# A change to a kernel

A Trainium2 kernel in Tile. Each change is traced through the code before it is run; then its result is given, and at the end why.

## The inputs

From the reference program:

~~~python
kernel_name = 'mk_conv_attn_hybrid_d4_conv_nhwc128_9c205d'
~~~

The reference program's inputs, by name, type and shape:

~~~text
x: float32 [8, 56, 56, 128]
L0_conv_w_in: float32 [128, 128]
L0_conv_b_in: float32 [128]
L0_conv_dw_w: float32 [128, 1, 3, 3]
L0_conv_dw_b: float32 [128]
L0_conv_bn_g: float32 [128]
L0_conv_bn_b: float32 [128]
L0_conv_bn_m: float32 [128]
L0_conv_bn_v: float32 [128]
L0_conv_w_off: float32 [128, 72]
L0_conv_b_off: float32 [72]
L0_conv_w_msk: float32 [128, 36]
L0_conv_b_msk: float32 [36]
L0_conv_w_out: float32 [128, 128]
L0_conv_b_out: float32 [128]
L0_conv_ln1_g: float32 [128]
L0_conv_ln1_b: float32 [128]
L0_conv_w_fc1: float32 [128, 512]
L0_conv_b_fc1: float32 [512]
L0_conv_w_fc2: float32 [512, 128]
L0_conv_b_fc2: float32 [128]
L0_conv_ln2_g: float32 [128]
L0_conv_ln2_b: float32 [128]
L0_conv_gamma1: float32 [128]
L0_conv_gamma2: float32 [128]
L2_attn_W_k: float32 [128, 128]
L2_attn_W_q: float32 [128, 128]
L2_attn_W_v: float32 [128, 128]
L2_attn_W_o: float32 [128, 128]
L2_ffn_gate_w: float32 [64, 128]
L2_ffn_gate_b: float32 [64]
L2_ffn_weight1: float32 [64, 129, 512]
L2_ffn_weight2: float32 [64, 513, 128]
L3_attn_w_in: float32 [384, 128]
L3_attn_w_out: float32 [128, 128]
L3_attn_b_out: float32 [128]
L3_attn_ln_w: float32 [128]
L3_ffn_gate_w: float32 [64, 128]
L3_ffn_gate_b: float32 [64]
L3_ffn_weight1: float32 [64, 129, 512]
L3_ffn_weight2: float32 [64, 513, 128]
~~~

## The kernel

This version passes the check below. Parts that the changes do not touch are left out, as marked.

~~~python
from contextlib import ExitStack
import concourse.bass as bass
import concourse.tile as tile
from concourse import mybir
from concourse._compat import with_exitstack
from concourse.masks import make_identity
F32 = mybir.dt.float32
I32 = mybir.dt.int32
AF = mybir.ActivationFunctionType
ALU = mybir.AluOpType
AX = mybir.AxisListType
PSUM = bass.MemoryType.PSUM
DRAM = bass.MemoryType.DRAM
NB, IH, IW, C = 8, 56, 56, 128
S = IH * IW
T = 112
NT = S // T
GT = 4
NG = NT // GT
QC = GT * T
# ... lines 21 to 28 left out
PH, PX, NX = 7, 4, 14
SW = PX + 4
KP = (PH + 4) * SW
R4 = 4 * C
WB, WCOLS, WSTEP, WITER, WEPS = 64, NB * S * C // 64, 9, 5, 0.01
WHALF = WCOLS // 2
HD, DK = 8, 16
H3, D3 = 4, 32
E, HID, EG = 64, 512, 4
# ... lines 38 to 40 left out
TG, NTT = 4, NB * S // 128
QB, NJ = 512, S // 512
REST = S - NJ * QB
# ... lines 44 to 92 left out
def transpose_group(nc, k, ps, tag, dst, src, copy):
    p = ps.tile([128, GT, T], F32, tag=tag, name="p_tr")
    for i in range(GT):
        nc.tensor.transpose(p[:, i, :], src[:, i, :], k.ident[:T, :T])
    copy(dst, p.rearrange("p a b -> p (a b)"))
def conv_layer(tc, k, x, w, z):
    nc = tc.nc
    n_batch = x.shape[0]
    with ExitStack() as ctx:
        cp = ctx.enter_context(tc.tile_pool(name="l0c", bufs=1))
        dp = ctx.enter_context(tc.tile_pool(name="l0d", bufs=1, space=DRAM))
# ... lines 104 to 115 left out
        q.w1 = cp.tile([C, R4], F32, name="w1")
        nc.sync.dma_start(q.w1, w["w_fc1"])
        q.w2 = cp.tile([C, 4, C], F32, name="w2")
        nc.sync.dma_start(q.w2, w["w_fc2"].rearrange("(f p) c -> p f c", p=128))
        q.b1 = col(nc, cp, w["b_fc1"], "b1")
        q.b_out = col(nc, cp, w["b_out"], "b_out")
        q.b2 = col(nc, cp, w["b_fc2"], "b2")
# ... lines 123 to 133 left out
        with ExitStack() as pre:
            ip = pre.enter_context(tc.tile_pool(name="l0i", bufs=1))
# ... lines 136 to 175 left out
            hp = pre.enter_context(tc.tile_pool(name="l0h", bufs=2))
# ... lines 177 to 345 left out
def sample_near(tc, k, q, n_batch):
    nc = tc.nc
    with ExitStack() as ctx:
        bp = ctx.enter_context(tc.tile_pool(name="snb", bufs=1))
        op = ctx.enter_context(tc.tile_pool(name="sno", bufs=1))
        xp = ctx.enter_context(tc.tile_pool(name="snx", bufs=3))
        hp = ctx.enter_context(tc.tile_pool(name="snh", bufs=1))
        rp = ctx.enter_context(tc.tile_pool(name="snr", bufs=2))
        wp = ctx.enter_context(tc.tile_pool(name="snw", bufs=2))
        ps = ctx.enter_context(tc.tile_pool(name="sns", bufs=4, space=PSUM))
        pst = ctx.enter_context(tc.tile_pool(name="snt", bufs=2, space=PSUM))
        psp = ctx.enter_context(tc.tile_pool(name="snp", bufs=2, space=PSUM))
        WS = KP * GRP + SW * GRP - (PX - 1) * GRP
# ... lines 359 to 365 left out
        def weights(n):
            nc.gpsimd.memset(windows[:, :, :, : 5 * GRP], 0.0)
            for r0 in range(0, PH, 2):
# ... lines 369 to 392 left out
                for p in range(NP):
                    i, j = p // 3, p % 3
                    pr = rp.tile([T, 2 * PX, 3, 3 * GRP], F32, name="pr")[:, : n_r * PX]
# ... lines 396 to 405 left out
        def turn(t):
            first = t * WS - (t // PX * SW + t % PX) * GRP
# ... lines 408 to 411 left out
            copy = nc.vector.tensor_copy if t % 3 == 2 else nc.scalar.copy
# ... lines 413 to 438 left out
        def finish(n, r, xt, zt):
            p = ps.tile([C, QC], F32, tag="m", name="p_y")
            nc.tensor.matmul(
                p,
                q.w_out,
                smp[:, r * GT : (r + 1) * GT].rearrange("p t a -> p (t a)"),
                start=True,
                stop=True,
            )
            yT = wp.tile([C, QC], F32, name="yT")
            nc.scalar.activation(yT, p, AF.Identity, bias=q.b_out)
            yield from mlp(tc, k, q, wp, ps, n, r, yT, xt, zt)
# ... lines 451 to 454 left out
        drain([weights(0)])
# ... lines 456 to 529 left out
    nc.scalar.activation(mT, p, AF.Identity, bias=q.b2)
# ... lines 531 to 538 left out
def sample_any(tc, k, q, x, n):
    nc = tc.nc
    with ExitStack() as ctx:
        bp = ctx.enter_context(tc.tile_pool(name="sab", bufs=1))
        wp = ctx.enter_context(tc.tile_pool(name="saw", bufs=1))
        ps = ctx.enter_context(tc.tile_pool(name="sap", bufs=6, space=PSUM))
        idx = bp.tile([T, NT, GP], I32, name="idx")
        wt = bp.tile([T, NT, GP, 4], F32, name="wt4")
        with tc.tile_pool(name="sac", bufs=1) as tp:
            corner_table(tc, k, q, x, n, tp, ps)
        with tc.tile_pool(name="saa", bufs=1) as tp:
# ... lines 550 to 590 left out
def corner_table(tc, k, q, x, n, bp, ps):
# ... lines 592 to 596 left out
    xp = bp.tile([C, XPAD], F32, name="xp")
# ... lines 598 to 616 left out
    for i in range(PT):
# ... lines 618 to 631 left out
        src = p.rearrange("p c (g d) -> p g c d", g=GRP)
# ... lines 633 to 653 left out
    py = bp.tile([T, 1], F32, name="py")
# ... lines 655 to 683 left out
    at = bp.tile([T, 2, NT, GP], F32, name="at")
# ... lines 685 to 724 left out
def whiten_layer(tc, k, z, y):
    nc = tc.nc
    n_half = -(-WCOLS // WSTEP) // 2
    first = (0, -WHALF % WSTEP)
# ... lines 729 to 731 left out
    with ExitStack() as ctx:
        bp = ctx.enter_context(tc.tile_pool(name="l1b", bufs=1))
        wp = ctx.enter_context(tc.tile_pool(name="l1w", bufs=3))
        sp = ctx.enter_context(tc.tile_pool(name="l1s", bufs=2))
        ps = ctx.enter_context(tc.tile_pool(name="l1p", bufs=3, space=PSUM))
# ... lines 737 to 749 left out
        for h in range(2):
            rows = slice(h * WB, (h + 1) * WB)
# ... lines 752 to 813 left out
        for _ in range(WITER):
# ... lines 815 to 834 left out
        for c in range(0, WHALF, WC):
# ... lines 836 to 848 left out
            for h in range(2):
                k_, off = divmod(h * WHALF + c, IW * C)
# ... lines 851 to 857 left out
def load_tokens(nc, dst, src):
    nc.sync.dma_start(dst, src.rearrange("(t p) c -> p t c", p=T))
# ... lines 860 to 875 left out
def attention_keys(tc, k, w, yv, kT_out, va_out, low, bias, small, sels):
    nc = tc.nc
    n_b = yv.shape[0]
    with ExitStack() as ctx:
        cp = ctx.enter_context(tc.tile_pool(name="akc", bufs=1))
        zero = cp.tile([128, S], F32, name="zero")
        nc.gpsimd.memset(zero, 0.0)
        for sel in sels:
            rows = sel.rearrange("(r s) o -> r (s o)", s=S)
            for a in range(0, n_b * E, 128):
                nc.scalar.dma_start(rows[a : a + 128], zero)
        bp = ctx.enter_context(tc.tile_pool(name="akb", bufs=2))
        ps = ctx.enter_context(tc.tile_pool(name="akp", bufs=6, space=PSUM))
        vas = []
        for i in range(2):
            va = cp.tile([128, 2, KT, 4, 32], F32, name=f"va{i}")
# ... lines 892 to 897 left out
        for n in range(n_b):
# ... lines 899 to 914 left out
            kT = bp.tile([128, 2, S], F32, name="kT", bufs=1)
# ... lines 916 to 931 left out
            va = vas[n % 2]
# ... lines 933 to 963 left out
        nc.vector.tensor_scalar(bias, low, 1.0, None, ALU.subtract)
# ... lines 965 to 969 left out
def first_rows(nc, pool):
    first = pool.tile([128, 2], F32, name="first")
    nc.gpsimd.memset(first[:E, :1], 0.0)
    nc.gpsimd.memset(first[E:, :1], float(S))
    nc.gpsimd.iota(
        first[:, 1:],
        pattern=[[0, 1]],
        base=0,
        channel_multiplier=S,
# ... lines 979 to 993 stand in the diff
    yield "any"
    idx = wp.tile([128, 8], mybir.dt.uint32, name="idx")
    nc.vector.max_index(idx, best, pr)
    ntop = wp.tile([128, 1], F32, name="ntop")
    nc.vector.tensor_scalar(ntop, best[:, :1], -1.0, None, ALU.mult)
    for _ in range(pause):
        yield "any"
    tots = wp.tile([128, parts], F32, name="tots")
    for i in range(parts):
        some = pr[:, i * n : (i + 1) * n]
        nc.scalar.activation(
            some, some, AF.Exp, bias=ntop, accum_out=tots[:, i : i + 1]
        )
        if pause:
            yield "any"
    vals = wp.tile([128, 8], F32, name="vals")
    nc.scalar.activation(vals, best, AF.Exp, bias=ntop)
    at = wp.tile([128, 2, 8], F32, name="at")
# ... lines 1012 to 1036 left out
        for _ in range(min(pause, 2)):
# ... lines 1038 to 1056 left out
    for _ in range(1 + pause):
# ... lines 1058 to 1060 left out
    for j in range(8):
# ... lines 1062 to 1069 left out
        if pause and j % 2:
            yield "any"
    nc.vector.tensor_reduce(pool, got.rearrange("p j c -> p c j"), AX.X, ALU.add)
    if pause:
        yield "any"
# ... lines 1075 to 1077 left out
    nc.vector.tensor_copy(x_out, p)
    if not pause:
        yield from spread_values()
# ... lines 1081 to 1098 stand in the diff
        psa = ctx.enter_context(tc.tile_pool(name="ata", bufs=1, space=PSUM))
# ... lines 1100 to 1105 stand in the diff
        for g in range(2):
            for j in range(4):
                a = 64 * g + DK * j
                nc.sync.dma_start(wo[32 * j : 32 * j + DK, g], w.wo[a : a + DK])
# ... lines 1110 to 1136 stand in the diff
                va.rearrange("p t j d -> p (t j d)"),
                va_in[n, g, :, c * QB : c * QB + tiles * 128],
            )
            keys[n, g, c] = kT, va
        def key_tile(n, g, t, j):
            kT = keys[n, g, t // 4][0]
            m = min(128, S - 128 * t)
            a = t % 4 * 128
            return kT[32 * j : 32 * j + 32, a : a + m]
# ... lines 1146 to 1148 left out
        def scores(b, i):
            kind, ts = b.steps[i]
            q = keys[b.n, b.g, b.j][0]
            width = q.shape[1]
            m = min(128, S - 128 * ts[0])
            ss = [pss.tile([128, 2, QB], F32, tag="s", name="p_s") for _ in range(2)]
            for u, t in enumerate(ts):
                for j in range(4):
# ... lines 1157 to 1159 left out
                        q[32 * j : 32 * j + 32],
                        start=True,
                        stop=True,
# ... lines 1163 to 1174 stand in the diff
                return
# ... lines 1176 to 1182 stand in the diff
                nc.vector.transpose(
                    x[:, :, a, 2 * h : 2 * h + 2].rearrange("p q h b f -> p (h b) q f"),
                    e.rearrange("p h (b q f) -> p (h b) q f", b=4, q=4),
# ... lines 1186 to 1192 stand in the diff
                if {u, v} == {2, 3}:
                    nc.gpsimd.tensor_copy(dst, src)
                else:
                    nc.sync.dma_start(dst, src)
            for u in range(4):
                r = slice(32 * u, 32 * u + 32)
                nc.gpsimd.tensor_copy(into[r, u], x[r, u])
        def weighted(b, i, av):
            kind, ts = b.steps[i]
            es = exps.pop((b, i))
            width = keys[b.n, b.g, b.j][0].shape[1]
            m = min(128, S - 128 * ts[0])
            for u, t in enumerate(ts):
                for j in range(4):
                    nc.tensor.matmul(
# ... lines 1208 to 1211 left out
                        stop=(i == len(b.steps) - 1 and u == len(ts) - 1),
                    )
        def transposed_sums(b, i):
            yt = turned.pop((b, i))
            p = psm.tile([128, QB], F32, tag="a", name="p_t")
            for c in range(4):
                if c == 2:
                    yield
                for j in range(4):
                    nc.tensor.matmul(
                        p[32 * j : 32 * j + 32, : QB // 2],
                        value_tile(b.n, b.g, 4 * b.j + c, j),
                        yt[:, :, :, j, c].rearrange("p q a f -> p a q f"),
                        start=(c == 0),
                        stop=(c == 3),
                    )
            add(b, i // 2, p[:, : QB // 2], [i % 2])
        def add(b, c, p, halves):
            if (b.n, b.g, c) not in accs:
                accs[b.n, b.g, c] = ap.tile([128, QB], F32, name="acc"), set()
            acc, begun = accs[b.n, b.g, c]
            some = begun & set(halves)
            assert some in (set(), set(halves))
            to = acc[:, halves[0] * (QB // 2) : (halves[-1] + 1) * (QB // 2)]
            if some:
                nc.vector.tensor_tensor(to, to, p, ALU.add)
            else:
                nc.vector.tensor_copy(to, p)
# ... lines 1240 to 1248 stand in the diff
                rows = slice(c * QB, c * QB + width)
# ... lines 1250 to 1256 stand in the diff
                nc.vector.transpose(x.rearrange("p b d -> p (b d)"), acc)
                r = wp.tile([128, QB // 32], F32, name="r")[:, : width // 32]
                nc.vector.reciprocal(r, x[:, :, DK])
# ... lines 1260 to 1266 left out
                yield "any"
                yield "any"
                yield "pe"
                p = psm.tile([128, 4, C], F32, tag="a", name="p_o")[:m, :nt]
                for i in range(nt):
                    nc.tensor.matmul(
                        p[:, i], acc[:, i * m : (i + 1) * m], wo[:, g], start=True, stop=True
                    )
                nc.vector.tensor_tensor(tg, tg, p, ALU.add)
# ... lines 1276 to 1282 stand in the diff
                st = wp.tile([128, 4, 6], F32, name="st")
                mv = wp.tile([128, 4, 2], F32, name="mv")
                for i in range(nt):
                    nc.vector.bn_stats(st[:m, i], tg[:, i])
# ... lines 1287 to 1291 left out
                yield "any"
                yield "any"
                yield "any"
# ... lines 1295 to 1297 left out
                yield "any"
                xn = wp.tile([128, 4, C], F32, tag="xn", name="xn")[:m, :nt]
                for i in range(nt):
                    nc.scalar.activation(
                        xn[:, i],
                        tg[:, i],
                        AF.Identity,
                        bias=ms[:, i : i + 1],
                        scale=rs[:, i : i + 1],
                    )
                yield "any"
                yield "pe"
                p = psm.tile([128, QB], F32, tag="a", name="p_xt")[:, :width]
# ... lines 1311 to 1314 left out
                xT = wp.tile([C, QB], F32, name="xT")[:, :width]
                nc.scalar.copy(xT, p)
                yield "any"
                yield "pe"
                e = slice(E * h, E * h + E)
# ... lines 1320 to 1333 stand in the diff
                return False
            used = wants[0] == "pe"
            try:
                wants[0] = next(later[0])
            except StopIteration:
                later.pop(0)
                wants[0] = "any"
            return used
        def ready(at):
            return pend and at - pend[0][0] >= LAG
        line = [(b, i) for b in steps for i in range(len(b.steps))]
        for c in (0, NJ, 1, 2):
            load(0, 0, c)
# ... lines 1347 to 1352 stand in the diff
            if in_part in (4, 8, 12):
                load(b.n, b.g, 3 + in_part // 4 - 1)
            if in_part in (64, 70, 76, 82) and (b.n, b.g) != parts[-1]:
                nxt = parts[parts.index((b.n, b.g)) + 1]
                load(*nxt, (0, NJ, 1, 2)[(in_part - 64) // 6])
# ... lines 1358 to 1360 left out
            want = later and wants[0] == "pe"
            if half:
                next(half.pop(), None)
                turn_taken = True
                go_on(False)
            elif ready(at) and not (turn_taken and want):
                half.append(transposed_sums(*pend.pop(0)[1]))
                next(half[0])
                go_on(False)
            else:
                turn_taken = False
                go_on(True)
            if i == 0:
                av = psa.tile([128, QB], F32, tag="av", name="av")
            weighted(b, i, av)
# ... lines 1376 to 1389 stand in the diff
            if ends and ends[0][0] <= at and not any(
# ... lines 1391 to 1431 stand in the diff
        nc.tensor.transpose(
            p[:, i].rearrange("p j d -> p (j d)"),
            av_sb[:, i * T : (i + 1) * T],
# ... lines 1435 to 1438 left out
    nc.vector.tensor_tensor(
        att[:, c * GT : (c + 1) * GT, 64 * g : 64 * g + 64].rearrange(
            "p i (j d) -> p i j d", j=4
        ),
        p[:, :, :, :DK],
# ... lines 1444 to 1450 stand in the diff
        wp = ctx.enter_context(tc.tile_pool(name="anw", bufs=3))
        pss = ctx.enter_context(tc.tile_pool(name="ans", bufs=2, space=PSUM))
        psa = ctx.enter_context(tc.tile_pool(name="ana", bufs=2, space=PSUM))
        psm = ctx.enter_context(tc.tile_pool(name="anm", bufs=2, space=PSUM))
        kT = bp.tile([128, S], F32, name="kT")
# ... lines 1456 to 1462 stand in the diff
        nc.gpsimd.memset(top, 0.0)
        n = S // 8
        for t in range(NT):
            for j in range(4):
                rows = slice(32 * j, 32 * j + DK)
                for c in range(4):
                    p = pss.tile([T, 2, 512], F32, tag="s", name="p_max")
                    for u in range(2):
                        a = (2 * c + u) * n
                        nc.tensor.matmul(
                            p[:, u, :n],
                            qT[rows, t * T : (t + 1) * T],
                            kT[rows, a : a + n],
# ... lines 1476 to 1498 left out
        for c in range(NG):
            av = psa.tile([128, QC], F32, tag="av", name="av")
            for t, m in key_tiles():
                for jj in range(2):
                    s = pss.tile([128, 2, 512], F32, tag="s", name="p_s")
                    for u in range(2):
                        rows = slice(32 * (2 * jj + u), 32 * (2 * jj + u) + 32)
# ... lines 1506 to 1528 left out
    nc.vector.tensor_reduce(top, pr, AX.X, ALU.max, negate=True)
    tot = wp.tile([E, 1], F32, name="tot")
    nc.scalar.activation(pr, pr, AF.Exp, bias=top, accum_out=tot)
# ... lines 1532 to 1537 left out
def route(tc, k, t_sb, gate_w, gate_b, pool_out, sel_out):
    nc = tc.nc
    with ExitStack() as ctx:
        bp = ctx.enter_context(tc.tile_pool(name="rtb", bufs=1))
        wp = ctx.enter_context(tc.tile_pool(name="rtw", bufs=2))
        ps = ctx.enter_context(tc.tile_pool(name="rtp", bufs=4, space=PSUM))
        ps1 = ctx.enter_context(tc.tile_pool(name="rtp1", bufs=1, space=PSUM))
        xn = bp.tile([T, NT, C], F32, name="xn")
        xT = bp.tile([C, S], F32, name="xT")
        norm_and_transpose(nc, k, wp, ps, "m", t_sb, xn, xT)
        pr = bp.tile([E, S], F32, name="pr")
        for c in range(NG):
            cols = slice(c * QC, (c + 1) * QC)
            p = ps.tile([E, QC], F32, tag="m", name="p_g")
            nc.tensor.matmul(p, gate_w, xT[:, cols], start=True, stop=True)
            nc.vector.tensor_scalar(pr[:, cols], p, gate_b, None, ALU.add)
        sel = bp.tile([E, S], F32, name="sel")
        select_tokens(nc, wp, pr, sel)
        nc.sync.dma_start(sel_out, sel)
        acc = ps1.tile([C, E], F32, name="acc")
        for g in range(NG):
            p = ps.tile([T, GT, E], F32, tag="m", name="p_sel")
            for i in range(GT):
                t = g * GT + i
                nc.tensor.transpose(
                    p[:, i], sel[:, t * T : (t + 1) * T], k.ident[:E, :E]
                )
            sT = wp.tile([T, GT, E], F32, name="sT")
            nc.scalar.copy(sT, p)
            for i in range(GT):
                t = g * GT + i
                nc.tensor.matmul(
                    acc, xn[:, t], sT[:, i], start=(t == 0), stop=(t == NT - 1)
                )
        out = wp.tile([C, E], F32, name="pooled")
        nc.vector.tensor_copy(out, acc)
        nc.sync.dma_start(pool_out, out)
def spread(tc, t_sb, sel_in, out_in):
    nc = tc.nc
    with ExitStack() as ctx:
        bp = ctx.enter_context(tc.tile_pool(name="spb", bufs=1))
        ps = ctx.enter_context(tc.tile_pool(name="spp", bufs=3, space=PSUM))
# ... lines 1580 to 1583 left out
        for g in range(NG):
# ... lines 1585 to 1590 left out
            tiles = slice(g * GT, (g + 1) * GT)
# ... lines 1592 to 1595 left out
        bp = ctx.enter_context(tc.tile_pool(name="lcb", bufs=1))
        wp = ctx.enter_context(tc.tile_pool(name="lcw", bufs=3))
        ps = ctx.enter_context(tc.tile_pool(name="lcp", bufs=4, space=PSUM))
# ... lines 1599 to 1633 left out
def context_weights(tc, k, w, pool, ctx_in, max_in):
    nc = tc.nc
    n_b = ctx_in.shape[0]
    cw = pool.tile([C, C], F32, name="cw")
    with ExitStack() as ctx:
        bp = ctx.enter_context(tc.tile_pool(name="cwb", bufs=1))
        ps = ctx.enter_context(tc.tile_pool(name="cwp", bufs=1, space=PSUM))
        parts = bp.tile([C, n_b, C + 1], F32, name="parts")
# ... lines 1642 to 1647 left out
        nc.scalar.activation(tops, tops, AF.Exp, bias=top)
# ... lines 1649 to 1671 left out
def linear_attention(tc, k, w, cw, t_sb, xT_in):
    nc = tc.nc
    G = GT * H3
    with ExitStack() as ctx:
        bp = ctx.enter_context(tc.tile_pool(name="lab", bufs=1))
        wp = ctx.enter_context(tc.tile_pool(name="law", bufs=3))
        ps = ctx.enter_context(tc.tile_pool(name="lap", bufs=6, space=PSUM))
# ... lines 1679 to 1681 left out
        for g in range(NG):
# ... lines 1683 to 1700 left out
            qT = wp.tile([C, QC], F32, name="qT")
# ... lines 1702 to 1720 left out
def pieces(lo, n):
    out = []
    while n:
        b, at = divmod(lo, S)
        m = min(n, S - at)
        out.append((b, at, m))
        lo, n = lo + m, n - m
    return out
def staggered(gens):
    flight = []
    for g in gens:
        flight.append(g)
        advance(flight, len(flight))
    while flight:
        advance(flight, len(flight))
# ... lines 1736 to 1761 stand in the diff
        for g in gs:
            self.fetch1(g)
            self.fetch2(g)
def expert_layer(tc, k, weights, x, out, between=None):
    nc = tc.nc
    n_b = out.shape[0]
    n_g = E // EG
    with ExitStack() as ctx:
        ctx.enter_context(tc.manual_schedule(engines=None))
        cp = ctx.enter_context(tc.tile_pool(name="elc", bufs=1))
        hp = ctx.enter_context(tc.tile_pool(name="elh", bufs=3))
        ps = ctx.enter_context(tc.tile_pool(name="elp", bufs=2, space=PSUM))
        o_all = cp.tile([128, n_g, C], F32, name="o_all")
        hs, hTs = {}, {}
        b1s, b2s = {}, {}
        def biases(g):
            es = slice(g * EG, g * EG + EG)
            b1s[g] = hp.tile([EG, HID], F32, name="b1")
            nc.scalar.dma_start(b1s[g], weights.weight1[es, C, :])
# ... lines 1781 to 1787 stand in the diff
                nc.tensor.matmul(p[r], x[:, g * EG + i], w1[:, i], start=True, stop=False)
            nc.tensor.matmul(p, k.rows4, b1, start=False, stop=True)
            hs[g] = hp.tile([128, HID], F32, name="h")
            nc.scalar.activation(hs[g], p, AF.Gelu)
        def turned(g):
            h = hs.pop(g)
            p = ps.tile([128, 4, 128], F32, tag="t", name="p_ht")
            for f in range(4):
                nc.tensor.transpose(p[:, f], h[:, f * 128 : (f + 1) * 128], k.ident)
# ... lines 1797 to 1803 stand in the diff
                for i in range(EG):
                    r = slice(32 * i, 32 * i + 32)
                    nc.tensor.matmul(
                        p[r], hT[:, f, r], w2[:, i, f], start=(f == 0), stop=False
                    )
            nc.tensor.matmul(p, k.rows4, b2, start=False, stop=True)
# ... lines 1810 to 1812 left out
        for i in range(n_g + 2):
            if i < n_g:
                hidden(i)
                if i + 2 < n_g:
                    weights.fetch1(i + 2)
# ... lines 1818 to 1820 left out
            if i > 1:
                result(i - 2)
                if i < n_g:
                    weights.fetch2(i)
# ... lines 1825 to 1837 left out
def spread_group(nc, pool, p, g, sel_in, oe):
    at = 0
# ... lines 1840 to 1843 left out
    for b, a, m in runs:
        rows = slice(E * (b % 2), E * (b % 2) + E)
# ... lines 1846 to 1848 left out
    for i in range(TG):
        b = (g * TG + i) * 128 // S
        rows = slice(E * (b % 2), E * (b % 2) + E) if len(runs) == 1 else slice(0, 2 * E)
# ... lines 1852 to 1870 left out
def bounded_sums(tc, k, w, t, sel_in, oe_in, qT_out, total):
    nc = tc.nc
    with ExitStack() as ctx:
        bp = ctx.enter_context(tc.tile_pool(name="bsb", bufs=1))
        sp = ctx.enter_context(tc.tile_pool(name="bss", bufs=3))
        wp = ctx.enter_context(tc.tile_pool(name="bsw", bufs=3))
        ps = ctx.enter_context(tc.tile_pool(name="bsp", bufs=3, space=PSUM))
# ... lines 1878 to 1886 left out
        def group(g):
            tg = t[:, g * TG : (g + 1) * TG]
# ... lines 1889 to 1947 left out
            qT = wp.tile([C, TG * 128], F32, name="qT", bufs=2)
# ... lines 1949 to 1955 left out
        bp = ctx.enter_context(tc.tile_pool(name="owb", bufs=1))
        ps = ctx.enter_context(tc.tile_pool(name="owp", bufs=1, space=PSUM))
# ... lines 1958 to 1987 left out
):
    nc = tc.nc
    gate_w, gate_b = gate
    HT = 2 * S // 128
    with ExitStack() as ctx:
        bp = ctx.enter_context(tc.tile_pool(name="orb", bufs=1))
        sp = ctx.enter_context(tc.tile_pool(name="ors", bufs=1))
        pp = ctx.enter_context(tc.tile_pool(name="orr", bufs=2))
        wp = ctx.enter_context(tc.tile_pool(name="orw", bufs=3))
        ps = ctx.enter_context(tc.tile_pool(name="orp", bufs=4, space=PSUM))
        ps2 = ctx.enter_context(tc.tile_pool(name="orq", bufs=2, space=PSUM))
        first = first_rows(nc, bp)
        prs = {}
# ... lines 2001 to 2003 left out
        def group(g):
            cols = slice(g * TG * 128, (g + 1) * TG * 128)
            qT = wp.tile([C, TG, 128], F32, name="qT", bufs=4)
# ... lines 2007 to 2019 left out
            tg = t[:, g * TG : (g + 1) * TG]
# ... lines 2021 to 2053 left out
            for b, a, m in pieces(g * TG * 128, TG * 128):
                if b // 2 not in prs:
                    prs[b // 2] = pp.tile([128, S], F32, name="pr")
# ... lines 2057 to 2060 left out
                nc.scalar.activation(
# ... lines 2062 to 2064 left out
                    bias=gate_b[r],
# ... lines 2066 to 2084 left out
def last_spread(tc, k, t, sel_in, oe_in, out):
    nc = tc.nc
    ov = flat_tiles(out)
    with ExitStack() as ctx:
        sp = ctx.enter_context(tc.tile_pool(name="lss", bufs=3))
        ps = ctx.enter_context(tc.tile_pool(name="lsp", bufs=6, space=PSUM))
        bp = ctx.enter_context(tc.tile_pool(name="lsb", bufs=1))
        oe = load_experts(nc, bp, oe_in)
        def group(g):
            tg = t[:, g * TG : (g + 1) * TG]
# ... lines 2095 to 2101 left out
    with tc.tile_pool(name="kbp", bufs=1, space=PSUM) as ps:
# ... lines 2103 to 2137 left out
def token_layers(tc, k, a, y, out):
    nc = tc.nc
    n_b = out.shape[0]
    with ExitStack() as ctx:
        cp = ctx.enter_context(tc.tile_pool(name="tlc", bufs=1))
        dp = ctx.enter_context(tc.tile_pool(name="tld", bufs=1, space=DRAM))
        t_a = dp.tile([n_b, S, C], F32, name="t_a")
        t_b = dp.tile([n_b, S, C], F32, name="t_b")
        t_c = dp.tile([n_b, S, C], F32, name="t_c")
        kT_d = dp.tile([n_b, 2, 128, S], F32, name="kT_d")
        va_d = dp.tile([n_b, 2, 128, KT * 128], F32, name="va_d")
# ... lines 2149 to 2151 left out
        sel_f = [dp.tile([n_b * E * S, 1], F32, name=f"sel_d{i}") for i in range(2)]
        sel_d = [
            a.rearrange("(n e s) o -> n e (s o)", n=n_b, e=E) for a in sel_f
        ]
        pool_d = [dp.tile([n_b, C, E], F32, name=f"pool_d{i}") for i in range(2)]
        oe_d = [dp.tile([n_b, E, C], F32, name=f"oe_d{i}") for i in range(2)]
        w = Consts()
        with (
            tc.tile_pool(name="tlp", bufs=2, space=PSUM) as ps,
            tc.tile_pool(name="tlr", bufs=1) as rp,
        ):
# ... lines 2163 to 2172 left out
            gates = [
                gate_weights(
                    nc, k, cp, rp, ps, a[f"L{i}_ffn_gate_w"], a[f"L{i}_ffn_gate_b"], f"gate{i}"
# ... lines 2176 to 2183 left out
        with tc.tile_pool(name="tlk", bufs=1) as rp:
# ... lines 2185 to 2187 left out
        yv = y.rearrange("n h w c -> n (h w) c")
        low = cp.tile([128, 1], F32, name="low")
        bias = cp.tile([128, 1], F32, name="bias")
        small = cp.tile([1, 1], I32, name="small")
        attention_keys(tc, k, w, yv, kT_d, va_d, low, bias, small, sel_f)
        qT_d = dp.tile([C, n_b * S], F32, name="qT_d")
# ... lines 2194 to 2229 stand in the diff
                total = up.tile([C, C + 1], F32, name="total")
                bounded_sums(tc, k, w, t, sel_d[0], oe_d[0], qT_d, total)
                cw2 = up.tile([C, 2 * C], F32, name="cw2")
                output_weights(tc, k, w, total, cw2)
                outputs_and_routes(
                    tc, k, w, cw2, gates[1], t, qT_d, t_p, sel_f[1], x, weights
                )
        with both.Else():
            for m in range(n_b // 2):
                nc.sync.dma_start(pairs[m], t_q[m])
            with tc.For_i(0, n_b) as n:
                with tc.tile_pool(name="tok2", bufs=1) as up:
                    tn = up.tile([T, NT, C], F32, name="t")
                    load_tokens(nc, tn, t_a[n])
                    spread(tc, tn, sel_d[0][n], oe_d[0][n])
                    nc.sync.dma_start(t_b[n].rearrange("(t p) c -> p t c", p=T), tn)
                    linear_context(tc, k, w, tn, xT_d[n], ctx_d[n], max_d[n])
            with tc.tile_pool(name="tok5", bufs=1) as up:
                cw = context_weights(tc, k, w, up, ctx_d, max_d)
                with tc.For_i(0, n_b) as n:
# ... lines 2250 to 2253 left out
                    gw, gb = gates[1]
# ... lines 2255 to 2262 left out
def conv_attn_hybrid_kernel(ctx, tc, a, out):
    cp = ctx.enter_context(tc.tile_pool(name="const", bufs=1))
    dp = ctx.enter_context(tc.tile_pool(name="between", bufs=1, space=DRAM))
    n_b = a["x"].shape[0]
# ... lines 2267 to 2287 left out
_OUT = ((NB, IH, IW, C), "float32")
def kernel(**inputs):
# ... lines 2290 to 2300 left out
    shape, dtype = _OUT
# ... lines 2302 to 2308 left out
~~~

## The check

Each version is built for the chip and then run in the instruction-level simulator with its race detector on. The run must end, and the outputs must be finite and agree with the reference within bounds. A version can fail by a data race, a semaphore race, a deadlock, NaN or inf, wrong values, a read of memory that it has not written, or a refusal by the build. The simulator fills memory that was never written with NaN and refuses most reads of bytes that still belong to an earlier tile. Tile gives a tile its slot at its first write; tiles of one tag take their slots in the order in which the code first writes them, while other ready work may be reordered; a deadlock over slots is found when the kernel is built. The race detector takes semaphore waits and drains, with what follows from them, as order. Queue order serves between TensorE's matmuls and transposes, except in the row-tile case below; on another engine it does not order a compute instruction's write after an earlier compute instruction's read, whatever the distance. It also counts as data races, when nothing orders them, two engines on one PSUM bank and 32-partition quadrant, reads included; two matmuls from different row tiles of one tiling mode into one bank and quadrant; and two Pool instructions in which different Q7 cores both read or both write the same 16 partitions, the cores being counted from each operand's start partition. A wait on an engine's compute instruction covers its earlier compute instructions. Most reads of SBUF or PSUM bytes last written under another tensor's name are refused, padding included.

## Change 1, to the kernel above

~~~diff
--- before.py
+++ after.py
@@ -979,15 +979,13 @@
         allow_small_or_imprecise_dtypes=True,
     )
     return first
-def choose(nc, k, wp, sp, ps, first, pr, m, rows, sel_out, x_out, pause=0):
+def choose(
+    nc, k, wp, sp, ps, first, pr, m, rows, sel_out, x_out, pause=0, bests=None
+):
     parts = 4 if pause else 1
     n = S // parts
     best = wp.tile([128, 8], F32, name="best")
-    if pause:
-        bests = wp.tile([128, parts, 8], F32, name="bests")
-        for i in range(parts):
-            nc.vector.max(bests[:, i], pr[:, i * n : (i + 1) * n])
-            yield "any"
+    if bests is not None:
         nc.vector.max(best, bests.rearrange("p a b -> p (a b)"))
     else:
         nc.vector.max(best, pr)
@@ -1081,18 +1079,18 @@
 class Block:
     def __init__(self, n, g, j, steps):
         self.n, self.g, self.j, self.steps = n, g, j, steps
-def attend(tc, k, w, bias, y, kT_in, va_in, t_out, gate, pool_out, sel_out):
+def attend(
+    tc, k, w, bias, y, kT_in, va_in, t_out, gate, xr, sel_out, room, room2, first_loads
+):
     nc = tc.nc
     n_b = y.shape[0]
     gate_w, gate_b = gate
     yf = y.rearrange("n h w c -> n (h w) c")
     with ExitStack() as ctx:
         ctx.enter_context(tc.manual_schedule(engines=None))
-        kp = ctx.enter_context(tc.tile_pool(name="atk", bufs=9))
+        kp = ctx.enter_context(tc.tile_pool(name="atk", bufs=2))
         bp = ctx.enter_context(tc.tile_pool(name="atb", bufs=1))
-        ep = ctx.enter_context(tc.tile_pool(name="ate", bufs=6))
-        xp = ctx.enter_context(tc.tile_pool(name="atx", bufs=2))
-        yp = ctx.enter_context(tc.tile_pool(name="aty", bufs=3))
+        vp = ctx.enter_context(tc.tile_pool(name="atv", bufs=1))
         ap = ctx.enter_context(tc.tile_pool(name="atc", bufs=13))
         wp = ctx.enter_context(tc.tile_pool(name="atw", bufs=1))
         pss = ctx.enter_context(tc.tile_pool(name="ats", bufs=3, space=PSUM))
@@ -1100,6 +1098,21 @@
         psm = ctx.enter_context(tc.tile_pool(name="atm", bufs=1, space=PSUM))
         dp = ctx.enter_context(tc.tile_pool(name="atd", bufs=1, space=DRAM))
         half_way = [dp.tile([S, C], F32, name=f"t_h{i}") for i in range(2)]
+        big = room.rearrange("p a b -> p (a b)")
+        def cut(ap, n):
+            return [ap[:, i : i + n] for i in range(0, ap.shape[1], n)]
+        squares = cut(big[:, : 5 * 8 * QB], 8 * QB)
+        kTs = cut(big[:, 5 * 8 * QB :], QB)
+        es_at = cut(room2[:, : 6 * 2 * QB], 2 * QB)
+        vas = cut(room2[:, 6 * 2 * QB :], QB)
+        more = vp.tile([128, (len(kTs) - len(vas)) * QB], F32, name="vas")
+        vas += cut(more, QB)
+        turns = {"x": (squares[:2], []), "y": (squares[2:], [])}
+        turns.update({"e": (es_at, []), "kT": (kTs, []), "va": (vas, [])})
+        def slot(name):
+            all_, used = turns[name]
+            used.append(None)
+            return all_[(len(used) - 1) % len(all_)]
         first = first_rows(nc, bp)
         wo = bp.tile([128, 2, C], F32, name="wo")
         nc.gpsimd.memset(wo, 0.0)
@@ -1110,27 +1123,30 @@
         parts = [(n, g) for n in range(n_b) for g in range(2)]
         steps = []
         for n, g in parts:
+            last = (n, g) == parts[-1]
             for j in range(NJ):
                 own = [("own", [t]) for t in (*range(4 * j, 4 * j + 4), KT - 1)]
                 others = [(j + d) % NJ for d in range(1, 4 if 2 * j < NJ else 3)]
+                if last:
+                    others = range(j + 1, NJ)
                 us = [2 * c + u for c in others for u in range(2)]
                 kinds = []
                 for i, u in enumerate(us):
                     kinds += [("off", [2 * u]), ("off", [2 * u + 1])]
-                    while len(own) * len(us) > 5 * (len(us) - 1 - i):
+                    while len(others) > 1 and len(own) * len(us) > 5 * (len(us) - 1 - i):
                         kinds.append(own.pop(0))
-                steps.append(Block(n, g, j, kinds))
-                if j == 2:
+                steps.append(Block(n, g, j, kinds + own))
+                if j == (0 if last else 2):
                     kinds = [("own", list(range(t, t + 8))) for t in range(0, KT - 1, 8)]
                     steps.append(Block(n, g, NJ, kinds + [("own", [KT - 1])]))
         keys, accs, exps, later, pend = {}, {}, {}, [], []
         def load(n, g, c):
             if c < NJ:
-                kT = kp.tile([128, QB], F32, name="kT")
-                va = kp.tile([128, 4, 4, 32], F32, name="va")
+                kT = slot("kT")
+                va = slot("va").rearrange("p (t j d) -> p t j d", t=4, j=4)
             else:
-                kT = kp.tile([128, REST], F32, name="kTr", bufs=2)
-                va = kp.tile([128, 1, 4, 32], F32, name="var", bufs=2)
+                kT = kp.tile([128, REST], F32, name="kTr")
+                va = kp.tile([128, 1, 4, 32], F32, name="var")
             m, tiles = kT.shape[1], va.shape[1]
             nc.sync.dma_start(kT, kT_in[n, g, :, c * QB : c * QB + m])
             nc.sync.dma_start(
@@ -1163,12 +1179,16 @@
                     )
             es = []
             for s in ss:
-                e = ep.tile([128, 2, QB], F32, name="e")
+                e = slot("e").rearrange("p (h f) -> p h f", h=2)
                 cols = slice(0, len(ts) * width)
                 nc.scalar.activation(e[:m, :, cols], s[:m, :, cols], AF.Exp, bias=bias[:m])
                 es.append(e)
             exps[b, i] = es
         turned = {}
+        def square(name):
+            return slot(name).rearrange(
+                "p (q a h b f) -> p q a h b f", q=4, a=2, h=4, b=4
+            )
         def turn(b, i):
             kind, (t, *_) = b.steps[i]
             if kind != "off":
@@ -1176,7 +1196,7 @@
             es = exps[b, i]
             a = t % 2
             if a == 0:
-                x = xp.tile([128, 4, 2, 4, 4, 32], F32, name="x")
+                x = square("x")
                 turned[b, t // 2] = x
             x = turned[b, t // 2]
             for h, e in enumerate(es):
@@ -1186,7 +1206,7 @@
                 )
             if a == 0:
                 return
-            into = yp.tile([128, 4, 2, 4, 4, 32], F32, name="y")
+            into = square("y")
             turned[b, t // 2] = into
             for u, v in MOVES:
                 dst, src = into[32 * v : 32 * v + 32, u], x[32 * u : 32 * u + 32, v]
@@ -1240,9 +1260,15 @@
             begun |= set(halves)
         def finish(n, g):
             h = n % 2
+            last = (n, g) == parts[-1]
+            queue = nc.scalar if last else nc.sync
             if g and h == 0:
                 prs[n // 2] = bp.tile([128, S], F32, name="pr")
-            for c in range(NJ + 1):
+            if g and h:
+                bests = bp.tile([128, NJ + 1, 8], F32, name="bests")
+            for c in (0, NJ, *range(1, NJ)) if last else range(NJ + 1):
+                while last and not summed(c):
+                    yield "any"
                 width = min(QB, S - c * QB)
                 m = min(128, width)
                 nt = width // m
@@ -1250,7 +1276,7 @@
                 t_sb = wp.tile([128, 4, C], F32, name="t", bufs=2)
                 tg = t_sb[:m, :nt]
                 src = half_way[h][rows] if g else yf[n, rows]
-                nc.sync.dma_start(tg, src.rearrange("(i p) c -> p i c", p=m))
+                queue.dma_start(tg, src.rearrange("(i p) c -> p i c", p=m))
                 acc = accs.pop((n, g, c))[0]
                 x = wp.tile([128, QB // 32, 32], F32, tag="xn", name="turned")
                 x = x[:, : width // 32]
@@ -1276,7 +1302,7 @@
                 yield "any"
                 at = slice(h * S + c * QB, h * S + c * QB + width)
                 dst = t_out[n // 2][at] if g else half_way[h][rows]
-                nc.sync.dma_start(dst.rearrange("(i p) c -> p i c", p=m), tg)
+                queue.dma_start(dst.rearrange("(i p) c -> p i c", p=m), tg)
                 if not g:
                     continue
                 pr = prs[n // 2]
@@ -1320,14 +1346,28 @@
                 p = psm.tile([128, QB], F32, tag="a", name="p_g")[e, :width]
                 nc.tensor.matmul(p, gate_w, xT, start=True, stop=True)
                 nc.vector.tensor_scalar(pr[e, rows], p, gate_b[e], None, ALU.add)
+                if h:
+                    nc.vector.max(bests[:, c], pr[:, rows])
             if g and h:
                 m = n // 2
-                out = wp.tile([C, 2, E], F32, name="pooled")
                 yield from choose(
-                    nc, k, wp, bp, psm, first, prs.pop(m), m, t_out[m], sel_out, out, 4
-                )
-                nc.sync.dma_start(pool_out[2 * m : 2 * m + 2].rearrange("n c e -> c n e"), out)
-        prs, ends = {}, []
+                    nc,
+                    k,
+                    wp,
+                    bp,
+                    psm,
+                    first,
+                    prs.pop(m),
+                    m,
+                    t_out[m],
+                    sel_out,
+                    xr[:, 2 * m : 2 * m + 2],
+                    0 if last else 4,
+                    bests,
+                )
+        prs, ends, ended = {}, [], set()
+        def summed(c):
+            return c in ended and not half and not any(x[1][1] // 2 == c for x in pend)
         wants = ["any"]
         def go_on(pe_free):
             if not later or (wants[0] == "pe" and not pe_free):
@@ -1347,6 +1387,7 @@
         scores(*line[0])
         turn(*line[0])
         av, in_part, turn_taken, half = None, 0, False, []
+        loads = list(first_loads)
         for at, (b, i) in enumerate(line):
             if b.j == 0 and i == 0:
                 in_part = 0
@@ -1376,14 +1417,19 @@
             kind, ts = b.steps[i]
             if kind == "off" and ts[0] % 2:
                 pend.append((at, (b, ts[0] // 2)))
+            last = (b.n, b.g) == parts[-1]
             if i == len(b.steps) - 1:
+                if last:
+                    ended.add(b.j)
                 if b.j < NJ:
                     add(b, b.j, av, [0, 1])
                 else:
                     acc = ap.tile([128, REST], F32, name="acc_r", bufs=3)
                     nc.vector.tensor_copy(acc, av[:, :REST])
                     accs[b.n, b.g, NJ] = acc, None
-                if b.j == NJ - 1:
+                if last and b.j == 0:
+                    later.append(finish(b.n, b.g))
+                if b.j == NJ - 1 and not last:
                     ends.append((at + 4, b.n, b.g))
             if at + 1 < len(line):
                 turn(*line[at + 1])
@@ -1391,41 +1437,46 @@
                 (x[1][0].n, x[1][0].g) == ends[0][1:] for x in pend
             ) and not half:
                 later.append(finish(*ends.pop(0)[1:]))
-        for _, x in pend:
-            half.append(transposed_sums(*x))
-        for x in half:
-            for _ in x:
-                pass
-        for _, n, g in ends:
-            later.append(finish(n, g))
+            if last and b.j in (NJ - 2, NJ - 1):
+                go_on(True)
+                squared = b.j == NJ - 1 or i > max(
+                    x for x, step in enumerate(b.steps) if step[0] == "off"
+                )
+                if squared and not pend and not half and len(loads) > 2:
+                    loads.pop(0)()
+        assert not pend and not half and not ends
         while later:
             go_on(True)
-def attend_any(tc, k, w, yv, kT_in, va_in, t_out, gate_w, gate_b, pool_out, sel_out):
+            if loads:
+                loads.pop(0)()
+        while loads:
+            loads.pop(0)()
+def attend_any(
+    tc, k, w, yv, kT_in, va_in, t_out, gate_w, gate_b, pool_out, sel_out, room
+):
     nc = tc.nc
     n_b = yv.shape[0]
+    t, att = room[:T, :NT], room[:T, NT : 2 * NT]
+    qT = room.rearrange("p a b -> p (a b)")[:, 2 * NT * C : 2 * NT * C + S]
     with tc.For_i(0, n_b) as n:
-        with tc.tile_pool(name="tok1", bufs=1) as tp:
-            t = tp.tile([T, NT, C], F32, name="t")
-            load_tokens(nc, t, yv[n])
-            with ExitStack() as ctx:
-                bp = ctx.enter_context(tc.tile_pool(name="aab", bufs=1))
-                wp = ctx.enter_context(tc.tile_pool(name="aaw", bufs=2))
-                att = bp.tile([T, NT, C], F32, name="att")
-                for g in range(2):
-                    attention_any(tc, k, w, kT_in[n, g], va_in[n, g], att, g)
-                psm = ctx.enter_context(tc.tile_pool(name="aam", bufs=2, space=PSUM))
-                for g in range(NG):
-                    tiles = slice(g * GT, (g + 1) * GT)
-                    aT = wp.tile([C, QC], F32, name="aT")
-                    transpose_group(nc, k, psm, "m", aT, att[:, tiles], nc.scalar.copy)
-                    p = psm.tile([T, GT, C], F32, tag="m", name="p_o")
-                    for i in range(GT):
-                        nc.tensor.matmul(
-                            p[:, i], aT[:, i * T : (i + 1) * T], w.wo, start=True, stop=True
-                        )
-                    nc.vector.tensor_tensor(t[:, tiles], t[:, tiles], p, ALU.add)
-            nc.sync.dma_start(t_out[n].rearrange("(t p) c -> p t c", p=T), t)
-            route(tc, k, t, gate_w, gate_b, pool_out[n], sel_out[n])
+        load_tokens(nc, t, yv[n])
+        with ExitStack() as ctx:
+            wp = ctx.enter_context(tc.tile_pool(name="aaw", bufs=2))
+            for g in range(2):
+                attention_any(tc, k, w, kT_in[n, g], va_in[n, g], att, qT, g)
+            psm = ctx.enter_context(tc.tile_pool(name="aam", bufs=2, space=PSUM))
+            for g in range(NG):
+                tiles = slice(g * GT, (g + 1) * GT)
+                aT = wp.tile([C, QC], F32, name="aT")
+                transpose_group(nc, k, psm, "m", aT, att[:, tiles], nc.scalar.copy)
+                p = psm.tile([T, GT, C], F32, tag="m", name="p_o")
+                for i in range(GT):
+                    nc.tensor.matmul(
+                        p[:, i], aT[:, i * T : (i + 1) * T], w.wo, start=True, stop=True
+                    )
+                nc.vector.tensor_tensor(t[:, tiles], t[:, tiles], p, ALU.add)
+        nc.sync.dma_start(t_out[n].rearrange("(t p) c -> p t c", p=T), t)
+        route(tc, k, t, gate_w, gate_b, pool_out[n], sel_out[n])
 def divide(nc, k, wp, psm, av_sb, att, g, c):
     p = psm.tile([T, GT, 4, 32], F32, tag="m", name="p_av")
     for i in range(GT):
@@ -1444,7 +1495,7 @@
         r.unsqueeze(3).to_broadcast([T, GT, 4, DK]),
         ALU.mult,
     )
-def attention_any(tc, k, w, kT_in, va_in, att, g):
+def attention_any(tc, k, w, kT_in, va_in, att, qT, g):
     nc = tc.nc
     with ExitStack() as ctx:
         bp = ctx.enter_context(tc.tile_pool(name="anb", bufs=1))
@@ -1456,7 +1507,6 @@
         nc.sync.dma_start(kT, kT_in)
         va = bp.tile([128, KT, 4, 32], F32, name="va")
         nc.sync.dma_start(va.rearrange("p t j d -> p (t j d)"), va_in)
-        qT = bp.tile([128, S], F32, name="qT")
         nc.vector.tensor_scalar(qT, kT, w.one16, None, ALU.subtract)
         part = bp.tile([T, NT, 4, 4], F32, name="part")
         top = bp.tile([T, NT, 4, 32], F32, name="top")
@@ -1736,26 +1786,22 @@
 def flat_tiles(ap):
     return ap.rearrange("n s c -> (n s) c").rearrange("(i p) c -> p i c", p=128)
 class Weights:
-    def __init__(self, nc, pool, weight1, weight2):
-        self.nc, self.pool = nc, pool
+    def __init__(self, nc, room, weight1, weight2):
+        self.nc = nc
         self.weight1, self.weight2 = weight1, weight2
-        self.w1, self.w2 = {}, {}
-        for g in range(2):
-            self.w1[g] = pool.tile([C, EG, HID], F32, name="w1")
-            self.w2[g] = pool.tile([128, EG, 4, C], F32, name="w2")
+        n = EG * HID
+        r = [room[:, i * n : (i + 1) * n] for i in range(4)]
+        self.w1 = [x.rearrange("p (e h) -> p e h", e=EG) for x in r[:2]]
+        self.w2 = [x.rearrange("p (e f c) -> p e f c", e=EG, f=4) for x in r[2:]]
     def fetch1(self, g):
-        if g not in self.w1:
-            self.w1[g] = self.pool.tile([C, EG, HID], F32, name="w1")
         self.nc.sync.dma_start(
-            self.w1[g],
+            self.w1[g % 2],
             self.weight1[g * EG : g * EG + EG, :C, :].rearrange("e d h -> d e h"),
         )
     def fetch2(self, g):
-        if g not in self.w2:
-            self.w2[g] = self.pool.tile([128, EG, 4, C], F32, name="w2")
         for i in range(EG):
             self.nc.sync.dma_start(
-                self.w2[g][:, i],
+                self.w2[g % 2][:, i],
                 self.weight2[g * EG + i, :HID, :].rearrange("(f p) o -> p f o", p=128),
             )
     def begin(self, gs=range(2)):
@@ -1781,7 +1827,7 @@
             b2s[g] = hp.tile([EG, C], F32, name="b2", bufs=5)
             nc.scalar.dma_start(b2s[g], weights.weight2[es, HID, :])
         def hidden(g):
-            w1, b1 = weights.w1.pop(g), b1s.pop(g)
+            w1, b1 = weights.w1[g % 2], b1s.pop(g)
             p = ps.tile([128, HID], F32, tag="h", name="p_h")
             for i in range(EG):
                 r = slice(32 * i, 32 * i + 32)
@@ -1797,7 +1843,7 @@
             hTs[g] = hp.tile([128, 4, 128], F32, name="hT")
             nc.vector.tensor_copy(hTs[g], p)
         def result(g):
-            w2, b2 = weights.w2.pop(g), b2s.pop(g)
+            w2, b2 = weights.w2[g % 2], b2s.pop(g)
             hT = hTs.pop(g)
             p = ps.tile([128, C], F32, tag="o", name="p_o")
             for f in range(4):
@@ -2194,36 +2240,68 @@
         t_q = [dp.tile([2 * S, C], F32, name=f"t_q{i}") for i in range(n_b // 2)]
         t_p = [dp.tile([2 * S, C], F32, name=f"t_p{i}") for i in range(n_b // 2)]
         pairs = t_a.rearrange("(m h) s c -> m (h s) c", h=2)
+        tp = ctx.enter_context(tc.tile_pool(name="tlt", bufs=1))
+        t = tp.tile([128, NTT, C], F32, name="t_all")
+        xr = tp.tile([C, n_b, E], F32, name="xr")
+        room2 = tp.tile([128, 4 * EG * HID], F32, name="room2")
+        weights = Weights(nc, room2, a["L2_ffn_weight1"], a["L2_ffn_weight2"])
+        def tokens(m, h):
+            at, n = 49 * m + 25 * h, 25 - h
+            nc.sync.dma_start(
+                t[:, at : at + n],
+                t_q[m].rearrange("(i p) c -> p i c", p=128)[:, 25 * h : 25 * h + n],
+            )
+        first_loads = [
+            lambda m=m, h=h: tokens(m, h) for m in range(n_b // 2 - 1) for h in range(2)
+        ] + [lambda g=g: weights.begin([g]) for g in range(2)]
         taken = nc.values_load(small[0:1, 0:1], min_val=0, max_val=1)
         with tc.If(taken > 0) as both:
-            attend(tc, k, w, bias, y, kT_d, va_d, t_q, gates[0], pool_d[0], sel_f[0])
+            attend(
+                tc,
+                k,
+                w,
+                bias,
+                y,
+                kT_d,
+                va_d,
+                t_q,
+                gates[0],
+                xr,
+                sel_f[0],
+                t,
+                room2,
+                first_loads,
+            )
         with both.Else():
             gw, gb = gates[0]
-            attend_any(tc, k, w, yv, kT_d, va_d, t_a, gw, gb[:E], pool_d[0], sel_d[0])
+            attend_any(
+                tc,
+                k,
+                w,
+                yv,
+                kT_d,
+                va_d,
+                t_a,
+                gw,
+                gb[:E],
+                pool_d[0],
+                sel_d[0],
+                t,
+            )
             for m in range(n_b // 2):
                 nc.sync.dma_start(t_q[m], pairs[m])
-        tp = ctx.enter_context(tc.tile_pool(name="tlt", bufs=1))
-        t = tp.tile([128, NTT, C], F32, name="t_all")
-        x = tp.tile([C, E, 32], F32, name="x")
+            nc.sync.dma_start(xr, pool_d[0].rearrange("n c e -> c n e"))
+            for f in first_loads:
+                f()
+        qp = ctx.enter_context(tc.tile_pool(name="tlx", bufs=1))
+        x = qp.tile([C, E, 32], F32, name="x")
         nc.gpsimd.memset(x, 0.0)
-        xr = tp.tile([C, n_b, E], F32, name="xr")
-        nc.sync.dma_start(xr, pool_d[0].rearrange("n c e -> c n e"))
         nc.vector.tensor_copy(x[:, :, :n_b], xr.rearrange("c n e -> c e n"))
-        def some_tokens(g):
-            m, h = divmod(g, 2)
-            if m < n_b // 2:
-                at, n = 49 * m + 25 * h, 25 - h
-                nc.sync.dma_start(
-                    t[:, at : at + n],
-                    t_q[m]
-                    .rearrange("(i p) c -> p i c", p=128)[:, 25 * h : 25 * h + n],
-                )
-        with tc.tile_pool(name="tle", bufs=2) as ep:
-            weights = Weights(nc, ep, a["L2_ffn_weight1"], a["L2_ffn_weight2"])
-            weights.begin()
-            expert_layer(tc, k, weights, x, oe_d[0], some_tokens)
-        fp = ctx.enter_context(tc.tile_pool(name="tlf", bufs=2))
-        weights = Weights(nc, fp, a["L3_ffn_weight1"], a["L3_ffn_weight2"])
+        def last_tokens(i):
+            if i < 2:
+                tokens(n_b // 2 - 1, i)
+        expert_layer(tc, k, weights, x, oe_d[0], last_tokens)
+        weights = Weights(nc, room2, a["L3_ffn_weight1"], a["L3_ffn_weight2"])
         bounded = nc.values_load(fits[0:1, 0:1], min_val=0, max_val=1)
         with tc.If(bounded > 0) as both:
             with tc.tile_pool(name="tlu", bufs=1) as up:
~~~

### Trace

1. Diff inventory.
 - `choose`: drops its `bests` tile and the four split maxima with their yields; gains a `bests` argument.
 - `attend` pools: `ate`, `atx`, `aty` and the big `kT`/`va` tiles go; slices of `room` (t_all) and `room2` plus one `vas` tile replace them, rotated by `slot`.
 - `steps`: the last part (7,1) takes `others = range(j + 1, NJ)`, own steps may trail, and the REST block follows j=0.
 - `load`, `scores`, `turn`: use slots.
 - `finish`: scalar queue, new chunk order and `summed` waits for the last part; `bests` is filled per chunk; `xr` is written directly.
 - Main loop: `ended`, early `finish`, token loads during the tail.
 - `attend_any`, `attention_any`: t, att, qT are cut from `room`.
 - `Weights`: fixed double buffers in `room2`.
 - `token_layers`: t, xr and room2 are created before the If; x after it.

2. Geometry. NTT = 8*3136/128 = 196, so `room` has 196*128 = 25088 columns. Squares take 5*8*512 = 20480, leaving 4608 = 9*512: nine kTs. `room2` has 4*4*512 = 8192 columns; es take 6*1024 = 6144, leaving 2048: four vas. `more` has (9-4)*512 columns: nine vas. The counts match the old 9, 6, 2 and 3 buffers. No slice overlaps another.

3. Space. The removed attend tiles were 9*(2048+2048) + 6*4096 + 5*16384 = 143360 bytes. Now it is 100352 + 32768 + 10240 = 143360. xr adds 2048, while `pooled` leaves. This growth is small. In the Else branch `route` stands over 135168 bytes outside; the later Else already ran token layers over t_all, x, xr and the 32 KiB weight pool, about 143 KB, plus its own 14336-byte tn. Moving att and qT into the room offsets the rest of `attend_any`. The space question closes without a full sum.

4. Does a rotating slot lose data still to be read? A pool would have refused that; a slice of one tile would be overwritten in program order. The kT sequence has six per part: load 6p+6 (next part's c=0) lands on 6p-3, part p-1's c=3. Next part's c=3 at in_part 4 lands on part p's c=0, after that one's last use; the loads keep the old order, which built. Non-last parts have two or three `others`, so `len(others) > 1` changes nothing there.

5. Are keys present in the last part? For j=0, us has 10 entries. Own pops when len(own)*10 > 5*(9-i): after i=0, 2, 4, 6, 8. Off pairs end at steps 1, 4, 6, 9, 11, 14, 16, 19, 21, 24. c=3 is first wanted at step 10 and loaded at 4; c=4 at about 15, loaded at 8; c=5 at about 20, loaded at 12. All are loaded in time, including the one-ahead `scores`.

6. Does a y square get overwritten before `transposed_sums` reads it? Three y slots exist, and y of pair k+3 is written by `turn(*line[at+1])`, one step before its own step. The smallest s(k+3)-s(k) is 7 (4 to 11 in j=0; 15 to 22 at the j=1/j=2 join). The old minimum was 8, as at the j=0/j=1 join. So the sums must start by s+5. They start at s+LAG, with a step lost when a "pe" want intervenes. LAG's line is left out. Pairs in j=0 come every 2.5 steps and a sum occupies two, leaving slack for the few "pe" wants of finish(7,0), one per chunk. The REST block then gives four steps without off work. No printed line shows an overrun; this remains a risk.

7. Is the half-block coverage right? Pairs (j,c) with j<c occur once: direct into j, transposed into c. c's acc therefore holds own, own block's off, and transposed from smaller j. The assert `some in (set(), set(halves))`: for c=0 begun is empty; for c≥1 both halves came from block 0 long before block c ends. It holds. `summed(c)` demands the block ended, `half` empty, and no pend targeting c; x[1][1] is ts[0]//2, so //2 gives c. The order 0, NJ, 1.. follows block order, so the generator cannot starve.

8. Acc pool of 13. Last-part accs need slots that earlier finishes have freed, up to finish(6,1)'s c=4. The last is now needed at about step 25 instead of about 50. finish(6,1) begins near the start of part (7,0), 94 steps earlier, and must reach its fifth chunk, roughly 50 yields. Margin remains, though some yields stand in left-out lines.

9. Tail. j=4 runs off, off, off, off and five own; j=5 has five own. The last pend entry is at j=4 step 3, with ten steps to drain before the assert. For j=5 `max` over no off steps is short-circuited by `b.j == NJ - 1 or`. Token loads for m=0..2 cover tiles 0..146, 18816 columns, inside the squares (20480), and run only with pend and half empty and no off step left. kTs are untouched. t_q[2] was written by finish(5,1), two generators before finish(7,0). Weight loads into room2 (`len(loads) > 2` holds them back) come after the main loop, when es and vas are finished; Tile tracks write after read.

10. `bests`: seven chunks of 8 = 56 columns, all written before `choose`. `pr[:, rows]` covers 128 partitions; the lower 64 were written by finish(n-1,1), since h=0 created the pr. The REST chunk has 64 columns, enough for eight maxima. The top eight of chunk tops equal the overall top eight. pause=0 takes the branch `if not pause: yield from spread_values()`, whose body is unseen; pause=0 is also the default used elsewhere.

11. Scalar-queue DMAs wait on earlier-issued vector and PE work only; in manual order every wait points backward in the program, so no cycle forms. half_way written through sync and read through scalar is ordered by Tile's tracked dependence.

12. `xr` is written for columns 2m and 2m+1 with m=0..3, all eight, in the If; by DMA from pool_d in the Else. t is complete after `tokens(3, 0)` and `tokens(3, 1)`: tiles 147..171 and 172..195. Both branches run `first_loads`.

13. `Weights`: hidden(i) reads w1[i%2], then fetch1(i+2) rewrites it; result(i-2) reads w2[i%2], then fetch2(i) rewrites it. Correct parity. L3 reuses room2 after L2's readers. Its `begin` call is not printed, but the interface is unchanged.

14. `attend_any`: t, att, qT occupy 3584+3584+3136 = 10304 columns of 25088, disjoint. All are the same tensor, so the name rule is kept. PSUM pools are unchanged, so the bank picture stays.

15. Weighing. No certain fault was found. The riskiest new access is the y square reuse at distance 7; `ready(at)` with the two-step drain bounds it provided LAG is small. If it failed, it would show as wrong values, with slot deadlock in `atc` next. The forecast is a pass.

Verdict before the run: it passes the check (chance of passing: 77 in 100).

### Result

The version deadlocked.

~~~text
DeadlockException: Deadlock detected!
Tile p_g_63981 (needed by I-63982, InstMatmult from kernel.py::1347) is waiting for a slot of tag 'a' of pool 'atm' (bufs=1); all of that tag's slots are held by p_t_63967.
If the tiles on a line above must be live at the same time, raise bufs= for their tag or give some of them another tag.
  line 2383, in kernel: with tile.TileContext(nc) as tc:
~~~

## Trying a fix

The message says that `p_g_63981`, for the matmul I-63982, waits for the only slot of tag 'a' in `atm`, held by `p_t_63967`. `p_g` comes from `finish`, `p_t` from `transposed_sums`, which yields at `c == 2` with half its matmuls and its `add` still to come. The main loop guards that gap with `go_on(False)`. Change 1 adds a second call, `go_on(True)`, for `b.j in (NJ - 2, NJ - 1)`. In a step that has just opened `p_t`, `half` is not empty, yet a "pe" want is served: `p_g` is asked for before the code that ends `p_t`, and in the manual schedule neither can proceed. `p_o` and `p_xt` share the tag and the fault. The call has to deny PE work while `half` is open; a second buffer would cost PSUM and leave the guard broken.

~~~diff
--- before.py
+++ after.py
@@ -1439,5 +1439,5 @@
                 later.append(finish(*ends.pop(0)[1:]))
             if last and b.j in (NJ - 2, NJ - 1):
-                go_on(True)
+                go_on(not half)
                 squared = b.j == NJ - 1 or i > max(
                     x for x, step in enumerate(b.steps) if step[0] == "off"
~~~

With `half` open, a "pe" want now waits until `transposed_sums` has run its last matmuls and `add`; in that step `half` is empty again, so the want is served. The other `go_on(True)` calls run with `half` empty. No space is added. The risk is the drain before `assert not pend and not half and not ends`: ten steps follow the last pair, and LAG is not printed. A race or wrong values hidden until now weigh more. Chance of passing: 82 in 100.

The patched version passed the check.

The run confirms that the one guarded call removes the deadlock, that `pend` drains before the assert and that no second fault that the check finds stood behind it; the patched version was not run on a chip. It cures the fault. It gives up only one chance per open `half` to serve a "pe" want; the early `finish` and the tail loads of the change stay.

## Why change 1 failed

A tile that is written on both sides of a `yield` keeps its slot across it, so with `bufs=1` and a manual schedule a write of another tile of that tag on the same engine must not come before the holder's remaining writes. In a manual schedule the later code cannot be moved ahead to free the slot. Before the change the loop kept to this with `go_on(False)`, since `go_on` does not advance past a "pe" want when `pe_free` is false.

On a chip. The build stops while the instructions are being ordered, so no program exists and nothing reaches a chip.

The trace in hindsight. Step 9 walked the tail but tested the loads, the `max` over no off steps and the drain of `pend`; it never traced the added `go_on(True)`. Its own count placed a `pend` entry from j=4 step 3 in the tail, so sums are still being halved while that line runs. Step 14, "PSUM pools are unchanged, so the bank picture stays", stands under `attend_any`; no step asked who holds the one slot of `attend`'s tag "a" across a `yield`. Step 11's "in manual order every wait points backward in the program, so no cycle forms" is false as a rule: a slot wait points forward when the holder's last reader has not yet been traced. Its "vector and PE work only" is false too, though it decides nothing: the load of `tg` also waits for the scalar activations and the store that last read that slot of `t_sb`. Step 9 miscounts in "two generators before": `finish(5, 1)` comes three before `finish(7, 0)`, which changes nothing either.

The printed code showed it: the bare `yield` at `c == 2`, the single buffer of `psm`, and the `go_on(False)` after `next(half[0])`, to be set beside the new call. Step 15 ranked the y squares as riskiest, with slot deadlock in `atc` next; the run bore out neither.

To carry over. When a change adds a call that advances one generator while another may be suspended between the first write and the last use of a tile, check whether the advanced one can begin a tile of the same tag while no slot is free. If it can, and the holder's remaining uses come only later in a fixed order, the call needs a guard, such as the one that the existing calls carry, or the tag needs more `bufs`, or some of its tiles another tag.
